# A change to a kernel

A Trainium2 kernel in Tile for eight cores. Each change is traced through the code before it is run; then its result is given, and at the end why.

## The inputs

From the reference program:

~~~python
kernel_name = 'mk_perceiver_d1_seqx_r2_feef65'
~~~

The reference program's inputs, by name, type and shape, before any split over the cores:

~~~text
x: bfloat16 [1, 256, 512]
ctx_1024: bfloat16 [1, 25088, 512]
L0_xattn_Wq_c: bfloat16 [512, 512]
L0_xattn_bq_c: bfloat16 [512]
L0_xattn_Wk_s: bfloat16 [512, 512]
L0_xattn_bk_s: bfloat16 [512]
L0_xattn_Wv_s: bfloat16 [512, 512]
L0_xattn_bv_s: bfloat16 [512]
L0_xattn_Wq_s: bfloat16 [512, 512]
L0_xattn_bq_s: bfloat16 [512]
L0_xattn_Wk_c: bfloat16 [512, 512]
L0_xattn_bk_c: bfloat16 [512]
L0_xattn_Wv_c: bfloat16 [512, 512]
L0_xattn_bv_c: bfloat16 [512]
L0_xattn_Wg: bfloat16 [512, 1024]
L0_xattn_bg: bfloat16 [512]
L0_attn_Wq: bfloat16 [512, 1024]
L0_attn_bq: bfloat16 [1024]
L0_attn_Wk: bfloat16 [512, 1024]
L0_attn_bk: bfloat16 [1024]
L0_attn_Wv: bfloat16 [512, 1024]
L0_attn_bv: bfloat16 [1024]
L0_attn_Wo: bfloat16 [1024, 512]
L0_ffn_gate_w: bfloat16 [512, 32]
L0_ffn_shared_gate_w: bfloat16 [512, 1024]
L0_ffn_shared_up_w: bfloat16 [512, 1024]
L0_ffn_shared_down_w: bfloat16 [1024, 512]
L0_ffn_routed_gate_w: bfloat16 [32, 512, 1024]
L0_ffn_routed_up_w: bfloat16 [32, 512, 1024]
L0_ffn_routed_down_w: bfloat16 [32, 1024, 512]
~~~

## The kernel

This version passes the check below.

~~~python
import numpy as np
import ml_dtypes
from contextlib import ExitStack
from concourse import mybir, bass
BF = mybir.dt.bfloat16
F32 = mybir.dt.float32
AF = mybir.ActivationFunctionType
ALU = mybir.AluOpType
AX = mybir.AxisListType
R8 = ("core_a", "core_b", "hbm")
GROUPS = [list(range(8))]
EPS = 1e-5
SC = 1.0 / float(np.sqrt(512.0))
def input_shard_spec():
    return {
        "ctx_1024": (None, R8, None),
        "L0_xattn_Wk_s": (None, R8),
        "L0_xattn_Wq_s": (None, R8),
        "L0_xattn_Wv_s": (R8, None),
        "L0_xattn_Wv_c": (R8, None),
        "L0_xattn_Wg": (R8, None),
        "L0_attn_Wq": (None, R8),
        "L0_attn_Wk": (None, R8),
        "L0_attn_Wv": (None, R8),
        "L0_attn_bq": (R8,),
        "L0_attn_bk": (R8,),
        "L0_attn_bv": (R8,),
        "L0_ffn_shared_gate_w": (None, R8),
        "L0_ffn_shared_up_w": (None, R8),
        "L0_ffn_shared_down_w": (R8, None),
        "L0_ffn_routed_gate_w": (R8, None, None),
        "L0_ffn_routed_up_w": (R8, None, None),
        "L0_ffn_routed_down_w": (R8, None, None),
    }
def _tables():
    p = np.arange(128)
    ident = np.eye(128)
    avg = np.full((128, 128), 1.0 / 512.0)
    neg = np.where(p[None, :] > p[:, None], -1e30, 0.0)
    upper = (p[:, None] < p[None, :]).astype(np.float64)
    ones = np.ones((128, 128))
    sel_o = (p[:, None] % 16 == np.arange(16)[None, :]).astype(np.float64)
    sel_f = np.concatenate(
        [(np.arange(32)[None, :] == 16 * a + p[:, None] % 16) for a in range(2)], 1
    ).astype(np.float64)
    pair = np.zeros((128, 32))
    pair[np.arange(64), np.arange(64) // 2] = 0.5
    irow = np.zeros((128, 32))
    irow[0] = 256.0 * (np.arange(32) - 64)
    tb = np.concatenate([avg, 0 * avg, neg, upper, ones, sel_o, sel_f, pair, irow], 1)
    s = np.arange(128)
    tf = np.zeros((8, 128, 160), np.float32)
    for r in range(8):
        tf[r, :, :128] = ((4 * r + s // 32) * 256 + s % 32 - 64 * 256)[None, :]
        tf[r, :, 128:] = (np.arange(32) - 64)[None, :]
    return ident.astype(ml_dtypes.bfloat16), tb.astype(ml_dtypes.bfloat16), tf
def kernel(tc, ins, outs):
    nc = tc.nc
    ident_np, tb_np, tf_np = _tables()
    ident_d = nc.inline_tensor(ident_np, name="c_ident")
    tb_d = nc.inline_tensor(tb_np, name="c_tb")
    tf_d = nc.inline_tensor(tf_np, name="c_tf")
    X = lambda n: ins["L0_xattn_" + n]
    A = lambda n: ins["L0_attn_" + n]
    Fw = lambda n: ins["L0_ffn_" + n]
    ctx_d = ins["ctx_1024"][0]
    x_d = ins["x"][0]
    es = ExitStack()
    sb = es.enter_context(tc.sbuf_pool(name="sb", bufs=1))
    ps = es.enter_context(tc.psum_pool(name="ps", bufs=1))
    ov = es.enter_context(tc.sbuf_pool(name="ov", bufs=1))
    BASE = {"1": 0, "2": 33280, "3": 33280 + 25600, "4": 33280 + 51200}
    LIM = {"1": 33280, "2": 25600, "3": 25600, "4": 16384}
    used = {}
    def T(shape, dt, name, reg=None):
        if reg is None:
            return sb.tile(shape, dt, name=name)
        size = int(np.prod(shape[1:])) * (4 if dt == F32 else 2)
        off = used.get(reg, 0)
        used[reg] = off + (size + 31) // 32 * 32
        assert used[reg] <= LIM[reg[0]], (reg, used[reg])
        return ov.tile(shape, dt, name=name, offset=BASE[reg[0]] + off)
    def acc(name, shape=(128, 512), dt=F32, tag="acc"):
        return ps.tile(list(shape), dt, name=name, tag=tag, bufs=2)
    def tpt(name, shape=(128, 1024), dt=BF):
        return ps.tile(list(shape), dt, name=name, tag="tp", bufs=2)
    def smt(name, shape, dt=F32):
        return ps.tile(list(shape), dt, name=name, tag="sm", bufs=2)
    chain = []
    def load(out, in_, throttle=0, after=None):
        i = nc.sync.dma_start(out=out, in_=in_)
        if after is not None:
            tc.add_manual_dep(
                i.ins,
                after.ins.name,
                mybir.DependencyInfo(mybir.DependencyClass.Sync, mybir.DependencyReason.DATA),
                reason="order",
            )
        if throttle and len(chain) >= throttle:
            tc.add_manual_dep(
                i.ins,
                chain[-throttle].ins.name,
                mybir.DependencyInfo(mybir.DependencyClass.Sync, mybir.DependencyReason.DATA),
                reason="throttle",
            )
        chain.append(i)
        return i
    def coll(o, i, stream, **kw):
        with tc.collective(replica_groups=GROUPS, shared_outs=[o], sems=1, stream=stream) as cc:
            inc = cc.remote_dma_broadcast_einops(o, i, remote_sem=cc.sems[0], **kw)
            cc.wait_inc(cc.sems[0], inc, acquire=[o])
    mm = nc.tensor.matmul
    V = nc.vector
    S = nc.scalar
    warm = T([128, 512], BF, "warm")
    V.memset(warm[:], 0.0)
    tiny = T([128, 1], F32, "tiny")
    epsc = T([128, 1], F32, "epsc")
    nc.gpsimd.memset(epsc[:], EPS)
    nc.scalar.preload_act_table_set("natural_log_exp_and_others")
    S.activation(out=tiny[:], in_=epsc[:], func=AF.Ln)
    es.enter_context(tc.manual_schedule(engines={mybir.EngineType.PE, mybir.EngineType.SP}))
    wps = smt("wps", (128, 512))
    for j in range(9):
        mm(wps[:], warm[:, 0:128], warm[:], start=True, stop=True)
    ident = T([128, 128], BF, "ident")
    x_sb = T([128, 2, 512], BF, "x_sb")
    wqc = T([128, 4, 512], BF, "wqc", "1")
    wkc = T([128, 4, 512], BF, "wkc", "1")
    ctxT = T([128, 4, 3136], BF, "ctxT", "1")
    ctx = T([128, 25, 512], BF, "ctx", "2")
    Ssb = T([128, 2, 3136], F32, "Ssb", "3")
    wks = T([128, 4, 64], BF, "wks")
    wqs = T([128, 4, 65], BF, "wqs")
    rows = T([4, 128], BF, "rows")
    rows2 = T([8, 128], BF, "rows2")
    brow = T([1, 3, 512], BF, "brow")
    tb = T([128, 784], BF, "tb")
    tf = T([128, 160], F32, "tf")
    x_own = T([32, 512], BF, "x_own")
    ctxr = T([64, 512], BF, "ctxr")
    wv = T([64, 2048], BF, "wv")
    xv = x_d.rearrange("(s a t) h -> a s t h", s=8, a=2)
    def load_ctx(p, after=None, throttle=0):
        load(
            ctx[:, 2 * p:2 * p + 2, :],
            ctx_d[0:3072, :].rearrange("(p a) h -> p a h", p=128)[:, 2 * p:2 * p + 2, :],
            throttle, after,
        )
    load(x_sb[:, 0, :], xv[0])
    load(wks[:], X("Wk_s").rearrange("(k p) c -> p k c", p=128))
    wqv = X("Wq_c").rearrange("(k p) c -> p k c", p=128)
    load(wqc[:, 0:2, :], wqv[:, 0:2, :])
    load(x_sb[:, 1, :], xv[1])
    load(ident[:], ident_d[:, :])
    load(wqc[:, 2:4, :], wqv[:, 2:4, :])
    load(rows[0:4, :], X("bq_c").rearrange("(k p) -> k p", p=128))
    load_ctx(0)
    load_ctx(1)
    load(wqs[:, :, 0:64], X("Wq_s").rearrange("(k p) c -> p k c", p=128))
    for off, b, n in ((0, X("bq_s"), 4), (4, A("bq"), 1), (5, A("bk"), 1), (6, A("bv"), 1)):
        load(rows2[off:off + n, :], b.rearrange("(k p) -> k p", p=128))
    avg = tb[:, 0:128]
    neg = tb[:, 128:384]
    upper = tb[:, 384:512]
    ones = tb[:, 512:640]
    sel_o = tb[:, 640:656]
    sel_f = tb[:, 656:720].rearrange("p (a c) -> p a c", a=2)
    pair = tb[:, 720:752]
    irow = tb[0:1, 752:784]
    def rsqrt(t, n):
        S.activation(out=t, in_=t, func=AF.Ln, bias=epsc[0:n])
        return S.activation(out=t, in_=t, func=AF.Exp, scale=-0.5)
    kz = [T([128, 256], BF, "kz%d" % h) for h in range(2)]
    nc.gpsimd.memset(kz[0][64:128, :], 0.0)
    nc.gpsimd.memset(kz[1][0:64, :], 0.0)
    def ln_tok(out, in_, tag):
        st = T([128, 6], F32, "st" + tag)
        mv = T([128, 2], F32, "mv" + tag)
        V.bn_stats(out=st[:], in_=in_)
        V.bn_aggr(out=mv[:], in_=st[:])
        rs = T([128, 1], F32, "rs" + tag)
        S.activation(out=rs[:], in_=mv[:, 1:2], func=AF.Ln, bias=epsc[:])
        S.activation(out=rs[:], in_=rs[:], func=AF.Exp, scale=-0.5)
        V.tensor_scalar(out=out, in0=in_, scalar1=mv[:, 0:1], scalar2=rs[:], op0=ALU.subtract, op1=ALU.mult)
    def fold(wa, wb, tag):
        n = 64 if tag == "q" else 65
        pt = smt("fa" + tag, (128, 4, n))
        for o in range(4):
            for h in range(4):
                mm(pt[:, h, :], wa[:, o, 128 * h:128 * h + 128], wb[:, o, :], start=(o == 0 and h == 0), stop=(o == 3 and h == 3))
        w = T([128, 4, n], BF, "fw" + tag)
        if tag == "q":
            S.copy(out=w[:], in_=pt[:])
        else:
            V.tensor_copy(out=w[:], in_=pt[:])
        return w
    xn = T([128, 2, 512], BF, "xn")
    xnT = T([128, 4, 256], BF, "xnT")
    cols = T([128, 16], F32, "cols")
    colb = T([128, 16], BF, "colb")
    vs0 = ExitStack()
    vs0.enter_context(tc.manual_schedule(engines={mybir.EngineType.DVE, mybir.EngineType.Activation}))
    st = [T([128, 6], F32, "stx%d" % a) for a in range(2)]
    mv = [T([128, 2], F32, "mvx%d" % a) for a in range(2)]
    rs = [T([128, 1], F32, "rsx%d" % a) for a in range(2)]
    def ln_stat(a):
        V.bn_stats(out=st[a][:], in_=x_sb[:, a, :])
        V.bn_aggr(out=mv[a][:], in_=st[a][:])
        S.activation(out=rs[a][:], in_=mv[a][:, 1:2], func=AF.Ln, bias=epsc[:])
        S.activation(out=rs[a][:], in_=rs[a][:], func=AF.Exp, scale=-0.5)
    def ln_apply(a):
        V.tensor_scalar(out=xn[:, a, :], in0=x_sb[:, a, :], scalar1=mv[a][:, 0:1], scalar2=rs[a][:], op0=ALU.subtract, op1=ALU.mult)
        tp = tpt("tpx%d" % a, (128, 4, 128))
        for k in range(4):
            nc.tensor.transpose(tp[:, k, :], xn[:, a, 128 * k:128 * k + 128], ident[:])
        V.tensor_copy(out=xnT[:, :, 128 * a:128 * a + 128], in_=tp[:])
    ln_stat(0)
    ln_stat(1)
    ln_apply(0)
    fa = fold(wqc, wks, "q")
    tpb = smt("tpb", (128, 4), BF)
    nc.tensor.transpose(tpb[:], rows[:, :], ident[0:4, 0:4])
    ln_apply(1)
    S.copy(out=colb[:, 0:4], in_=tpb[:])
    pb = smt("pbq", (64, 1))
    for o in range(4):
        mm(pb[:], wks[:, o, :], colb[:, o:o + 1], start=(o == 0), stop=(o == 3))
    bq = T([64, 1], F32, "bq")
    S.copy(out=bq[:], in_=pb[:])
    q_sl = T([64, 256], BF, "q_sl")
    QT = T([128, 4, 256], BF, "QT")
    for a in range(2):
        ha = slice(128 * a, 128 * a + 128)
        pq = acc("pq%d" % a, (64, 128))
        for k in range(4):
            mm(pq[:], fa[:, k, :], xnT[:, k, ha], start=(k == 0), stop=(k == 3))
        qi = V.tensor_scalar(out=q_sl[:, ha], in0=pq[:], scalar1=bq[:], scalar2=None, op0=ALU.add)
        coll(QT[:, :, ha], q_sl[:, ha], "q%d" % a, repeat="R (j k) q -> S (R j) k q", sizes=dict(k=4, j=16))
    vs0.close()
    mxc = T([128, 2, 7], F32, "mxc")
    lc = T([128, 2, 7], F32, "lc")
    nm = [T([128, 2], F32, "nm%d" % j) for j in range(2)]
    O = [acc("O%d" % a, tag="O") for a in range(2)]
    Pt = {}
    def perm(ap, k):
        return ap.rearrange("p (c k) -> p k c", k=4)[:, k]
    def width(c):
        return 512 if c < 6 else 64
    def do_T(p, eng):
        n2 = 2 if p < 12 else 1
        rowsn = 128 if p < 12 else 64
        tp = tpt("tpc%d" % p, (128, 2, 4, 128))
        for tt in range(n2):
            for k in range(4):
                nc.tensor.transpose(
                    tp[:, tt, k, 0:rowsn], perm(ctx[0:rowsn, 2 * p + tt, :], k), ident[0:rowsn, 0:rowsn]
                )
        if p < 12:
            o = ctxT[:, :, 256 * p:256 * p + 256].rearrange("p k (t c) -> p t k c", t=2)
            i = tp[:]
        else:
            o = ctxT[:, :, 3072:3136]
            i = tp[:, 0, :, 0:64]
        if eng == "a":
            S.copy(out=o, in_=i)
        else:
            V.tensor_copy(out=o, in_=i)
    def do_S(c, mid=()):
        w = width(c)
        for a in range(2):
            if a and mid:
                do_T(*mid)
            sp = acc("sc%d_%d" % (c, a))
            for k in range(4):
                mm(sp[:, 0:w], QT[:, k, 128 * a:128 * a + 128], ctxT[:, k, 512 * c:512 * c + w], start=(k == 0), stop=(k == 3))
            V.tensor_scalar(
                out=Ssb[:, a, 512 * c:512 * c + w], in0=sp[:, 0:w], scalar1=1.0, scalar2=-3e38,
                op0=ALU.mult, op1=ALU.max, accum_out=mxc[:, a, c:c + 1],
            )
    def do_max(j, c1):
        V.tensor_reduce(out=nm[j][:], in_=mxc[:, :, 0:c1], axis=AX.X, op=ALU.max)
        V.tensor_scalar(out=nm[j][:], in0=nm[j][:], scalar1=-SC, scalar2=None, op0=ALU.mult)
    def do_E(c, j):
        w = width(c)
        Pt[c] = sb.tile([128, 2, 512], BF, name="P%d" % c, tag="P", bufs=4)
        for a in range(2):
            S.activation(
                out=Pt[c][:, a, 0:w], in_=Ssb[:, a, 512 * c:512 * c + w], func=AF.Exp,
                bias=nm[j][:, a:a + 1], scale=SC, accum_out=lc[:, a, c:c + 1],
            )
    PTs = {}
    def do_P(c):
        nt = 4 if c < 6 else 1
        rowsn = min(128, width(c))
        tp = tpt("tpp%d" % c, (128, 4, 2, 128))
        for tt in range(nt):
            for a in range(2):
                nc.tensor.transpose(tp[0:rowsn, tt, a, :], Pt[c][:, a, 128 * tt:128 * tt + rowsn], ident[:])
        PT = sb.tile([128, 4, 256], BF, name="PT%d" % c, tag="PT", bufs=3)
        V.tensor_copy(
            out=PT[0:rowsn, 0:nt, :].rearrange("p t (a q) -> p t a q", a=2), in_=tp[0:rowsn, 0:nt]
        )
        PTs[c] = PT
    def do_V(c, start, stop):
        nt = 4 if c < 6 else 1
        rowsn = min(128, width(c))
        for a in range(2):
            for tt in range(nt):
                t = 4 * c + tt
                mm(O[a][:], PTs[c][0:rowsn, tt, 128 * a:128 * a + 128], ctx[0:rowsn, t, :], start=start and tt == 0, stop=stop and tt == nt - 1)
    do_T(0, "a")
    load_ctx(2, qi, 5)
    load_ctx(3, None, 5)
    load(wkc[:], X("Wk_c").rearrange("(k p) c -> p k c", p=128))
    load_ctx(4, None, 5)
    load(ctxr[:], ctx_d.rearrange("(i n) h -> i n h", n=98)[:, 48:50, :])
    for j, n in enumerate(["Wv_s", "Wv_c"]):
        load(wv[:, 512 * j:512 * j + 512], X(n)[:, :])
    load(wv[:, 1024:2048], X("Wg")[:, :])
    for p in range(5, 12):
        load_ctx(p, None, 5)
    load(ctx[0:64, 24, :], ctx_d[3072:3136, :])
    pid = nc.sync.partition_id()
    load(x_own[:], x_d[bass.ds(pid * 32, 32), :])
    load(tf[:], tf_d[bass.ds(pid, 1), :, :].rearrange("o p f -> (o p) f"))
    load(tb[:], tb_d[:, :])
    for j, n in enumerate(["bv_s", "bv_c", "bg"]):
        load(brow[:, j, :], X(n).rearrange("(o f) -> o f", o=1))
    awq = T([128, 4, 128], BF, "awq", "3b")
    awk = T([128, 4, 128], BF, "awk", "3b")
    awv = T([128, 4, 128], BF, "awv", "3b")
    gw = T([128, 4, 32], BF, "gw", "3b")
    wsg = T([128, 4, 128], BF, "wsg", "3b")
    wsu = T([128, 4, 128], BF, "wsu", "3b")
    wsd = T([128, 512], BF, "wsd", "3b")
    awo = T([128, 8, 512], BF, "awo", "3b")
    wg = [T([128, 4, 1024], BF, "wg%d" % e) for e in range(4)]
    wu = [T([128, 4, 1024], BF, "wu%d" % e, [None, "3b", "4b", "4b"][e]) for e in range(4)]
    wd = T([128, 4, 8, 512], BF, "wd", "1b")
    TH = 6
    GATES = [56, 19, 20]
    do_T(1, "v")
    tpb2 = smt("tpb2", (128, 8), BF)
    nc.tensor.transpose(tpb2[:, 0:7], rows2[0:7, :], ident[0:7, 0:7])
    V.tensor_copy(out=cols[:, 8:11], in_=tpb2[:, 4:7])
    V.tensor_copy(out=wqs[:, :, 64], in_=tpb2[:, 0:4])
    do_S(0)
    do_T(2, "a")
    do_T(3, "v")
    do_S(1, (4, "a"))
    fb = fold(wkc, wqs, "k")
    do_T(5, "v")
    pk = smt("pk", (65, 256))
    for k in range(4):
        mm(pk[:], fb[:, k, :], xnT[:, k, :], start=(k == 0), stop=(k == 3))
    k_sl = T([64, 256], BF, "k_sl")
    beta = T([65, 256], BF, "beta")
    V.tensor_copy(out=k_sl[:], in_=pk[0:64])
    V.tensor_copy(out=beta[64:65, :], in_=pk[64:65])
    KT2 = T([128, 4, 256], BF, "KT2")
    coll(KT2[:], k_sl[:], "k", repeat="R (j k) q -> S (R j) k q", sizes=dict(k=4, j=16))
    wvT = T([128, 1024], BF, "wvT")
    WT = T([128, 16, 512], BF, "WT", "4")
    tpw = smt("tpw", (128, 16, 64), BF)
    for j in range(16):
        nc.tensor.transpose(tpw[:, j, :], wv[:, 128 * j:128 * j + 128], ident[0:64, 0:64])
    V.tensor_copy(out=wvT[:], in_=tpw[:].rearrange("p j o -> p (j o)"))
    do_T(6, "a")
    crT = T([128, 4, 64], BF, "crT")
    tpr = smt("tpr", (128, 4, 64), BF)
    for k in range(4):
        nc.tensor.transpose(tpr[:, k, :], perm(ctxr[:, :], k), ident[0:64, 0:64])
    V.tensor_copy(out=crT[:], in_=tpr[:])
    for j in range(4):
        coll(
            WT[:, 4 * j:4 * j + 4, :], wvT[:, 256 * j:256 * j + 256].rearrange("p (j o) -> p j o", j=4),
            "w%d" % j, repeat="R p j o -> S p j (R o)",
        )
    late = []
    def later(out, in_):
        late.append((out, in_))
    def load_w(w, src, es_=range(4)):
        for e in es_:
            for k in range(4):
                for hf in range(2):
                    cs = slice(512 * hf, 512 * hf + 512)
                    later(w[e][:, k, cs], Fw(src)[e, 128 * k:128 * k + 128, cs])
    def issue(n, after=None):
        for j in range(n):
            load(late[0][0], late[0][1], TH, after if j == 0 else None)
            late.pop(0)
    load_w(wg, "routed_gate_w")
    load_w(wu, "routed_up_w", (0,))
    for t_, n in ((awq, "Wq"), (awk, "Wk"), (awv, "Wv")):
        later(t_[:], A(n).rearrange("(k p) c -> p k c", p=128))
    for j in range(4):
        later(awo[:, 2 * j:2 * j + 2, :], A("Wo").rearrange("(k p) c -> p k c", p=128)[:, 2 * j:2 * j + 2, :])
    later(gw[:], Fw("gate_w").rearrange("(k p) c -> p k c", p=128))
    later(wsg[:], Fw("shared_gate_w").rearrange("(k p) c -> p k c", p=128))
    later(wsu[:], Fw("shared_up_w").rearrange("(k p) c -> p k c", p=128))
    later(wsd[:], Fw("shared_down_w")[:, :])
    for e in range(4):
        for k in range(8):
            later(wd[:, e, k, :], Fw("routed_down_w")[e, 128 * k:128 * k + 128, :])
    load_w(wu, "routed_up_w", (1, 2, 3))
    issue(GATES[0])
    do_S(2, (7, "v"))
    do_max(0, 3)
    do_E(0, 0)
    do_T(8, "v")
    do_S(3, (9, "v"))
    do_E(1, 0)
    do_T(10, "v")
    do_S(4, (11, "v"))
    do_T(12, "v")
    do_E(2, 0)
    do_P(0)
    do_S(5)
    do_P(1)
    do_S(6)
    do_max(1, 7)
    dA = T([128, 2], F32, "dA")
    V.tensor_tensor(out=dA[:], in0=nm[1][:], in1=nm[0][:], op=ALU.subtract)
    S.activation(out=dA[:], in_=dA[:], func=AF.Exp)
    do_E(3, 1)
    do_V(0, True, False)
    vs = ExitStack()
    vs.enter_context(tc.manual_schedule(engines={mybir.EngineType.DVE, mybir.EngineType.Activation}))
    do_E(4, 1)
    do_P(2)
    do_V(1, False, False)
    do_V(2, False, True)
    do_E(5, 1)
    do_E(6, 1)
    OA = T([128, 2, 512], BF, "OA")
    V.tensor_scalar(out=OA[:, 0, :], in0=O[0][:], scalar1=dA[:, 0:1], scalar2=None, op0=ALU.mult)
    S.activation(out=OA[:, 1, :], in_=O[1][:], func=AF.Copy, scale=dA[:, 1:2])
    do_P(3)
    xoT = T([128, 4, 32], F32, "xoT")
    tpo = smt("tpo", (128, 4, 32), BF)
    for k in range(4):
        nc.tensor.transpose(tpo[:, k, :], x_own[:, 128 * k:128 * k + 128], ident[0:32, 0:32])
    V.tensor_copy(out=xoT[:], in_=tpo[:])
    ml = T([128, 9, 4], F32, "ml")
    mine = T([128, 4], F32, "mine")
    la = T([128, 2], F32, "la")
    V.tensor_reduce(out=la[:], in_=lc[:, :, 0:3], axis=AX.X, op=ALU.add)
    V.tensor_reduce(out=mine[:, 2:4], in_=lc[:, :, 3:7], axis=AX.X, op=ALU.add)
    V.tensor_copy(out=mine[:, 0:2], in_=nm[1][:])
    V.tensor_tensor(out=la[:], in0=la[:], in1=dA[:], op=ALU.mult)
    V.tensor_tensor(out=mine[:, 2:4], in0=mine[:, 2:4], in1=la[:], op=ALU.add)
    V.tensor_copy(out=ml[:, 8, :], in_=mine[:])
    coll(ml[:, 0:8, :], mine[:], "m", repeat="R p f -> S p R f")
    for a in range(2):
        mm(O[a][:], ident[:], OA[:, a, :], start=True, stop=False)
    do_P(4)
    do_V(3, False, False)
    s2 = smt("s2", (64, 256))
    for k in range(4):
        mm(s2[:], crT[:, k, :], KT2[:, k, :], start=(k == 0), stop=False)
    mm(s2[:], ones[64:65, 0:64], beta[64:65, :], start=False, stop=True)
    m2 = T([64, 1], F32, "m2")
    V.tensor_reduce(out=m2[:], in_=s2[:], axis=AX.X, op=ALU.max)
    V.tensor_scalar(out=m2[:], in0=m2[:], scalar1=-SC, scalar2=None, op0=ALU.mult)
    p2 = T([64, 256], BF, "p2")
    l2 = T([64, 1], F32, "l2")
    S.activation(out=p2[:], in_=s2[:], func=AF.Exp, bias=m2[:], scale=SC, accum_out=l2[:])
    V.reciprocal(out=l2[:], in_=l2[:])
    V.tensor_scalar(out=p2[:], in0=p2[:], scalar1=l2[:], scalar2=None, op0=ALU.mult)
    do_P(5)
    do_P(6)
    do_V(4, False, False)
    nM = T([128, 2], F32, "nM")
    V.tensor_reduce(out=nM[:], in_=ml[:, 0:8, 0:2].rearrange("p r f -> p f r"), axis=AX.X, op=ALU.min)
    fr = T([128, 9, 2], F32, "fr")
    V.tensor_tensor(out=fr[:], in0=nM[:].unsqueeze(1).to_broadcast([128, 9, 2]), in1=ml[:, :, 0:2], op=ALU.subtract)
    S.activation(out=fr[:], in_=fr[:], func=AF.Exp)
    lr = T([128, 8, 2], F32, "lr")
    V.tensor_tensor(out=lr[:], in0=fr[:, 0:8, :], in1=ml[:, 0:8, 2:4], op=ALU.mult)
    rl = T([128, 2], F32, "rl")
    V.tensor_reduce(out=rl[:], in_=lr[:].rearrange("p r f -> p f r"), axis=AX.X, op=ALU.add)
    V.reciprocal(out=rl[:], in_=rl[:])
    V.tensor_tensor(out=rl[:], in0=rl[:], in1=fr[:, 8, :], op=ALU.mult)
    do_V(6, False, False)
    pbar = smt("pbar", (128, 2, 32))
    for a in range(2):
        mm(pbar[:, a, :], p2[:, 128 * a:128 * a + 128], pair[0:64, :], start=True, stop=True)
    pbarb = T([128, 2, 32], BF, "pbarb")
    V.tensor_copy(out=pbarb[:], in_=pbar[:])
    px = smt("px", (128, 4, 32))
    for k in range(4):
        for a in range(2):
            mm(px[:, k, :], xn[:, a, 128 * k:128 * k + 128], pbarb[:, a, :], start=(a == 0), stop=(a == 1))
    pxb = T([128, 4, 32], BF, "pxb")
    V.tensor_copy(out=pxb[:], in_=px[:])
    do_V(5, False, True)
    Osend = OA
    V.tensor_scalar(out=Osend[:, 0, :], in0=O[0][:], scalar1=rl[:, 0:1], scalar2=None, op0=ALU.mult)
    oi = S.activation(out=Osend[:, 1, :], in_=O[1][:], func=AF.Copy, scale=rl[:, 1:2])
    Orecv = T([128, 2, 512], BF, "Orecv")
    for a in range(2):
        coll(Orecv[:, a, :], Osend[:, a, :], "o%d" % a, rearrange="R (S t) f -> S (R t) f", sizes=dict(t=16))
    issue(GATES[1], oi)
    junk = acc("junk", tag="O")
    def keep_warm(n):
        for _ in range(n):
            mm(junk[:], warm[:, 0:128], warm[:], start=True, stop=True)
    def wmm(out, j, ot, rhs, start, stop):
        mm(out[:, ot, :], WT[:, j, 128 * ot:128 * ot + 128], rhs, start=start, stop=stop)
    def bmm(out, b, ot, start, stop):
        mm(out[:, ot, :], brow[:, b, 128 * ot:128 * ot + 128], one32, start=start, stop=stop)
    one32 = ones[0:1, 0:32]
    sv = smt("sv", (128, 4, 32))
    for ot in range(4):
        for k in range(4):
            wmm(sv, 4 + k, ot, pxb[:, k, :], k == 0 and ot == 0, False)
        bmm(sv, 1, ot, False, ot == 3)
    s2c = T([128, 4, 32], F32, "s2c")
    s2cb = T([128, 4, 32], BF, "s2cb")
    V.tensor_copy(out=s2c[:], in_=sv[:])
    V.tensor_copy(out=s2cb[:], in_=sv[:])
    xbase = T([128, 4, 32], F32, "xbase")
    V.tensor_tensor(out=xbase[:], in0=s2c[:], in1=xoT[:], op=ALU.add)
    vs.close()
    cp = acc("cp", (128, 4, 32))
    for ot in range(4):
        bmm(cp, 0, ot, ot == 0, False)
    zp = acc("zp", (128, 4, 32))
    for ot in range(4):
        bmm(zp, 2, ot, ot == 0, False)
        for k in range(4):
            wmm(zp, 12 + k, ot, s2cb[:, k, :], False, False)
    op = smt("op", (128, 4, 2, 16))
    for a in range(2):
        for k in range(4):
            mm(op[:, k, a, :], Orecv[:, a, 128 * k:128 * k + 128], sel_o, start=(a == 0 and k == 0), stop=(a == 1 and k == 3))
    OT = T([128, 4, 32], BF, "OT")
    V.tensor_copy(out=OT[:], in_=op[:].rearrange("p k a t -> p k (a t)"))
    for ot in range(4):
        for k in range(4):
            wmm(cp, k, ot, OT[:, k, :], False, k == 3 and ot == 3)
    c2sb = T([128, 4, 32], BF, "c2sb")
    V.tensor_copy(out=c2sb[:], in_=cp[:])
    dlt = T([128, 4, 32], F32, "dlt")
    V.tensor_tensor(out=dlt[:], in0=cp[:], in1=s2c[:], op=ALU.subtract)
    for ot in range(4):
        for k in range(4):
            wmm(zp, 8 + k, ot, c2sb[:, k, :], False, k == 3 and ot == 3)
    th = T([128, 4, 32], F32, "th")
    S.activation(out=th[:], in_=zp[:], func=AF.Exp, scale=-1.0)
    S.activation(out=th[:], in_=th[:], func=AF.Ln, bias=1.0)
    S.activation(out=th[:], in_=th[:], func=AF.Exp, scale=-1.0)
    x1 = T([128, 4, 32], F32, "x1")
    V.tensor_tensor(out=x1[:], in0=th[:], in1=dlt[:], op=ALU.mult)
    V.tensor_tensor(out=x1[:], in0=x1[:], in1=xbase[:], op=ALU.add)
    last_exp = []
    lis = []
    def ln_T(src, tag):
        xs = T([128, 4, 2, 32], BF, "lx" + tag)
        V.tensor_copy(out=xs[:, :, 0, :], in_=src[:])
        S.activation(out=xs[:, :, 1, :], in_=src[:], func=AF.Square)
        lp = smt("lp" + tag, (128, 2, 32))
        keep_warm(4 if tag == "2" else 2)
        for k in range(4):
            mm(lp[:], avg, xs[:, k], start=(k == 0), stop=(k == 3))
        mean = T([128, 32], F32, "lm" + tag)
        V.tensor_copy(out=mean[:], in_=lp[:, 0, :])
        var = T([128, 32], F32, "lv" + tag)
        V.tensor_tensor(out=var[:], in0=mean[:], in1=mean[:], op=ALU.mult)
        V.tensor_tensor(out=var[:], in0=lp[:, 1, :], in1=var[:], op=ALU.subtract)
        V.tensor_scalar(out=var[:], in0=var[:], scalar1=0.0, scalar2=None, op0=ALU.max)
        last_exp.append(rsqrt(var[:], 128))
        xc = T([128, 4, 32], F32, "lc" + tag)
        bc = lambda t: t[:].unsqueeze(1).to_broadcast([128, 4, 32])
        V.tensor_tensor(out=xc[:], in0=src[:], in1=bc(mean), op=ALU.subtract)
        o = T([128, 4, 32], BF, "lo" + tag)
        li = V.tensor_tensor(out=o[:], in0=xc[:], in1=bc(var), op=ALU.mult)
        lis.append(li)
        g = T([128, 8, 4, 32], BF, "lg" + tag)
        coll(g[:].rearrange("p r k t -> p r (k t)"), o[:].rearrange("p k t -> p (k t)"), "n" + tag, repeat="R p f -> S p R f")
        return g
    X2 = ln_T(x1, "2")
    issue(GATES[2], lis[0])
    keep_warm(9)
    pak = acc("pak", (128, 256))
    for k in range(4):
        mm(pak[:], awk[:, k, :], X2[:, :, k, :], start=(k == 0), stop=(k == 3))
    paq = acc("paq", (128, 256))
    for k in range(4):
        mm(paq[:], awq[:, k, :], X2[:, :, k, :], start=(k == 0), stop=(k == 3))
    S.activation(out=kz[0][0:64, :], in_=pak[0:64], func=AF.Identity, bias=cols[0:64, 9:10])
    S.activation(out=kz[1][64:128, :], in_=pak[64:128], func=AF.Identity, bias=cols[64:128, 9:10])
    qT = T([128, 256], BF, "aq")
    V.tensor_scalar(out=qT[:], in0=paq[:], scalar1=cols[:, 8:9], scalar2=None, op0=ALU.add)
    vp = smt("vp", (128, 2, 128))
    def tok(out, X, k, rhs, start, stop):
        for r in range(4):
            mm(out[1](r), X[:, 4 * out[0] + r, k, :], rhs, start=start, stop=stop, tile_position=(0, 32 * r))
    for a in range(2):
        for k in range(4):
            tok((a, lambda r: vp[32 * r:32 * r + 32, a, :]), X2, k, awv[:, k, :], k == 0, k == 3)
    vb = T([128, 2, 128], BF, "vb")
    S.copy(out=vb[:], in_=vp[:])
    as0 = acc("as0", (128, 2, 128))
    as1 = acc("as1", (128, 2, 256))
    mm(as1[:], ident[:], neg.unsqueeze(1).to_broadcast([128, 2, 256]), start=True, stop=False)
    for h in range(2):
        mm(as0[:, h, :], qT[:, 0:128], kz[h][:, 0:128], start=(h == 0), stop=(h == 1))
    for h in range(2):
        mm(as1[:, h, :], qT[:, 128:256], kz[h][:], start=False, stop=(h == 1))
    am = T([128, 2, 2], F32, "am")
    al = T([128, 2, 2], F32, "al")
    ap0 = T([128, 2, 128], BF, "ap0", "2b")
    ap1 = T([128, 2, 256], BF, "ap1", "2b")
    apt = tpt("apt", (128, 2, 3, 128))
    keep_warm(7)
    apT = T([128, 2, 3, 128], BF, "apT", "2b")
    with tc.manual_schedule(engines={mybir.EngineType.DVE, mybir.EngineType.Activation}):
        for a, (sc, pr) in enumerate(((as0, ap0), (as1, ap1))):
            V.tensor_reduce(out=am[:, a, :], in_=sc[:], axis=AX.X, op=ALU.max)
            V.tensor_scalar(out=am[:, a, :], in0=am[:, a, :], scalar1=-0.125, scalar2=None, op0=ALU.mult)
            for h in range(2):
                S.activation(out=pr[:, h, :], in_=sc[:, h, :], func=AF.Exp, bias=am[:, a, h:h + 1], scale=0.125, accum_out=al[:, a, h:h + 1])
        for a, pr in enumerate((ap0, ap1)):
            V.reciprocal(out=al[:, a, :], in_=al[:, a, :])
            for h in range(2):
                V.tensor_scalar(out=pr[:, h, :], in0=pr[:, h, :], scalar1=al[:, a, h:h + 1], scalar2=None, op0=ALU.mult)
        for h in range(2):
            nc.tensor.transpose(apt[:, h, 0, :], ap0[:, h, :], ident[:])
        for h in range(2):
            for b in range(2):
                nc.tensor.transpose(apt[:, h, 1 + b, :], ap1[:, h, 128 * b:128 * b + 128], ident[:])
        V.tensor_copy(out=apT[:, 0], in_=apt[:, 0])
        V.tensor_copy(out=apT[:, 1], in_=apt[:, 1])
    ao = smt("ao", (128, 256))
    for h in range(2):
        lo = slice(64 * h, 64 * h + 64)
        mm(ao[lo, 0:128], vb[:, 0, lo], apT[:, h, 0, :], start=True, stop=True)
        mm(ao[lo, 128:256], vb[:, 0, lo], apT[:, h, 1, :], start=True, stop=False)
        mm(ao[lo, 128:256], vb[:, 1, lo], apT[:, h, 2, :], start=False, stop=True)
    aob = T([128, 256], BF, "aob")
    ai = V.tensor_scalar(out=aob[:], in0=ao[:], scalar1=cols[:, 10:11], scalar2=None, op0=ALU.add)
    aor = T([128, 8, 32], BF, "aor")
    coll(aor[:], aob[:], "a", rearrange="R p (S t) -> S p R t")
    issue(len(late), ai)
    keep_warm(4)
    yo = smt("yo", (128, 4, 32))
    for ot in range(4):
        for r in range(8):
            mm(yo[:, ot, :], awo[:, r, 128 * ot:128 * ot + 128], aor[:, r, :], start=(r == 0), stop=(r == 7))
    x2 = T([128, 4, 32], F32, "x2")
    V.tensor_tensor(out=x2[:], in0=yo[:], in1=x1[:], op=ALU.add)
    X3 = ln_T(x2, "3")
    pre = nc.scalar.preload_act_table_set("silu_and_others")
    tc.add_manual_dep(
        pre.ins, last_exp[-1].ins.name,
        mybir.DependencyInfo(mybir.DependencyClass.NoSync, mybir.DependencyReason.DATA), reason="order",
    )
    keep_warm(7)
    x2h = T([128, 4, 32], BF, "x2h")
    x2l = T([128, 4, 32], BF, "x2l")
    V.tensor_copy(out=x2h[:], in_=x2[:])
    V.tensor_tensor(out=x2l[:], in0=x2[:], in1=x2h[:], op=ALU.subtract)
    x2p = tpt("x2p", (64, 256), F32)
    for src, first in ((x2h, True), (x2l, False)):
        for hh in range(2):
            for q in range(2):
                mm(x2p[32 * hh:32 * hh + 32, 128 * q:128 * q + 128], src[:, 2 * hh + q, :], ident[:], start=first and q == 0, stop=not first and q == 1, tile_position=(0, 32 * hh))
    keep_warm(4)
    x2n = T([64, 256], F32, "x2n", "2b")
    S.copy(out=x2n[:], in_=x2p[:])
    vs2 = ExitStack()
    vs2.enter_context(tc.manual_schedule(engines={mybir.EngineType.DVE, mybir.EngineType.Activation}))
    lg = smt("lg", (128, 2, 32))
    for a in range(2):
        for k in range(4):
            tok((a, lambda r: lg[32 * r:32 * r + 32, a, :]), X3, k, gw[:, k, :], k == 0, k == 3)
    X3t = T([128, 2, 512], BF, "X3t", "2b")
    tp3 = [acc("tp3%d" % a, (128, 4, 128)) for a in range(2)]
    for a in range(2):
        for k in range(4):
            tok((a, lambda r: tp3[a][32 * r:32 * r + 32, k, :]), X3, k, ident[:], True, True)
    sgu = smt("sgu", (128, 2, 256))
    for k in range(4):
        mm(sgu[:, 0, :], wsg[:, k, :], X3[:, :, k, :], start=(k == 0), stop=(k == 3))
    b32 = lambda t: t[:].unsqueeze(2).to_broadcast([128, 2, 32])
    iot = tf[:, 128:160].unsqueeze(1).to_broadcast([128, 2, 32])
    rmx = T([128, 2], F32, "rmx")
    V.tensor_reduce(out=rmx[:], in_=lg[:], axis=AX.X, op=ALU.max)
    score = T([128, 2], F32, "score")
    S.activation(out=score[:], in_=rmx[:], func=AF.Tanh, scale=0.5)
    e1 = T([128, 2, 32], F32, "e1")
    for a in range(2):
        V.scalar_tensor_tensor(out=e1[:, a, :], in0=lg[:, a, :], scalar=rmx[:, a:a + 1], in1=tf[:, 128:160], op0=ALU.is_equal, op1=ALU.mult)
    V.tensor_scalar(out=score[:], in0=score[:], scalar1=0.5, scalar2=0.5, op0=ALU.mult, op1=ALU.add)
    for a in range(2):
        S.activation(out=X3t[:, a, :], in_=tp3[a][:].rearrange("p k c -> p (k c)"), func=AF.Copy, scale=score[:, a:a + 1])
    rmn = T([128, 2], F32, "rmn")
    V.tensor_reduce(out=rmn[:], in_=e1[:], axis=AX.X, op=ALU.min)
    oh = T([128, 2, 32], BF, "oh")
    V.tensor_tensor(out=oh[:], in0=iot, in1=b32(rmn), op=ALU.is_equal)
    cm = smt("cm", (128, 3, 32))
    mm(cm[:, 0, :], ones[0:1, :], irow, start=True, stop=False)
    mm(cm[:, 1, :], ones[0:1, :], irow, start=False, stop=False)
    mm(cm[:, 0, :], upper, oh[:, 0, :], start=False, stop=False)
    mm(cm[:, 1, :], ones, oh[:, 0, :], start=False, stop=False)
    mm(cm[:, 1, :], upper, oh[:, 1, :], start=False, stop=False)
    for a in range(2):
        mm(cm[:, 2, :], ones, oh[:, a, :], start=False, stop=(a == 1))
    for k in range(4):
        mm(sgu[:, 1, :], wsu[:, k, :], X3[:, :, k, :], start=(k == 0), stop=(k == 3))
    key = T([128, 2], F32, "key")
    for a in range(2):
        V.scalar_tensor_tensor(
            out=e1[:, a, :], in0=oh[:, a, :], scalar=1.0, in1=cm[:, a, :], op0=ALU.mult, op1=ALU.mult, accum_out=key[:, a:a + 1]
        )
    D01 = T([128, 2, 128], BF, "D01", "2b")
    for a in range(2):
        V.tensor_scalar(out=D01[:, a, :], in0=tf[:, 0:128], scalar1=key[:, a:a + 1], scalar2=None, op0=ALU.is_equal)
    cmax = T([128, 1], F32, "cmax")
    cint = T([128, 1], mybir.dt.int32, "cint")
    V.tensor_reduce(out=cmax[:], in_=cm[:, 2, :], axis=AX.X, op=ALU.max)
    V.tensor_scalar(out=cint[:], in0=cmax[:], scalar1=-1.0, scalar2=None, op0=ALU.add)
    V.tensor_scalar(out=cint[:], in0=cint[:], scalar1=5, scalar2=None, op0=ALU.arith_shift_right)
    XG = T([128, 4, 128], BF, "XG", "2b")
    xgs = [acc("xg", (128, 4, 128), tag="O"), acc("xg2", (128, 4, 128))]
    for a in range(2):
        for k in range(4):
            mm(xgs[k // 2][:, k, :], X3t[:, a, 128 * k:128 * k + 128], D01[:, a, :], start=(a == 0 and k % 2 == 0), stop=(a == 1 and k % 2 == 1))
    V.tensor_copy(out=XG[:, 0], in_=xgs[0][:, 0])
    V.tensor_copy(out=XG[:, 1], in_=xgs[0][:, 1])
    S.copy(out=XG[:, 2:4], in_=xgs[1][:, 2:4])
    dt_p = tpt("dtp", (128, 256))
    for a in range(2):
        nc.tensor.transpose(dt_p[:, 128 * a:128 * a + 128], D01[:, a, :], ident[:])
    DT = T([128, 256], BF, "DT")
    V.tensor_copy(
        out=DT[:].rearrange("p (a s t) -> p s a t", s=8, a=2), in_=dt_p[:].rearrange("p (s a t) -> p s a t", s=8, a=2)
    )
    ssil = T([128, 256], F32, "ssil")
    S.activation(out=ssil[:], in_=sgu[:, 0, :], func=AF.Silu)
    sact = T([128, 256], BF, "sact")
    nat = lambda t: t.rearrange("p (s a t) -> p s a t", s=8, a=2)
    prm = lambda t: t[:].rearrange("p (a s t) -> p s a t", s=8, a=2)
    V.tensor_tensor(out=prm(sact), in0=nat(ssil[:]), in1=nat(sgu[:, 1, :]), op=ALU.mult)
    AT = T([128, 8, 128], BF, "AT", "2b")
    Gt, Ut = {}, {}
    def gu(pt, w, c0, c1):
        n = c1 - c0
        for k in range(4):
            for e in range(4):
                mm(pt[32 * e:32 * e + 32, 0:n], XG[:, k, 32 * e:32 * e + 32], w[e][:, k, c0:c1], start=(k == 0), stop=(k == 3), tile_position=(0, 32 * e))
    act = T([128, 1024], BF, "act", "2b")
    sil = T([128, 1024], BF, "sil", "2b")
    def act_mul(U, c0, c1):
        V.tensor_tensor(out=act[:, c0:c1], in0=sil[:, c0:c1], in1=U[:, 0:c1 - c0], op=ALU.mult)
    def act_T(c0, c1, eng):
        n = (c1 - c0) // 128
        tp = tpt("tpa%d" % c0, (128, n, 128))
        for j in range(n):
            nc.tensor.transpose(tp[:, j, :], act[:, c0 + 128 * j:c0 + 128 * j + 128], ident[:])
        o = AT[:, c0 // 128:c1 // 128, :]
        if eng == "a":
            S.copy(out=o, in_=tp[:])
        else:
            V.tensor_copy(out=o, in_=tp[:])
    rv = nc.values_load(cint[0:1, 0:1], min_val=0, max_val=7)
    G0 = acc("G0")
    gu(G0, wg, 0, 512)
    S.activation(out=sil[:, 0:512], in_=G0[:], func=AF.Silu)
    U0 = acc("U0", tag="O")
    gu(U0, wu, 0, 512)
    act_mul(U0, 0, 512)
    G1 = acc("G1")
    gu(G1, wg, 512, 1024)
    S.activation(out=sil[:, 512:1024], in_=G1[:], func=AF.Silu)
    act_T(0, 512, "v")
    U1a = acc("U1a", tag="O")
    gu(U1a, wu, 512, 768)
    act_mul(U1a, 512, 768)
    U1b = acc("U1b", tag="O")
    gu(U1b, wu, 768, 1024)
    act_mul(U1b, 768, 1024)
    Y = [acc("Y%d" % h, (128, 256)) for h in range(2)]
    def down(h, its):
        for it in its:
            for e in range(4):
                mm(Y[h][32 * e:32 * e + 32, :], AT[:, it, 32 * e:32 * e + 32], wd[:, e, it, 256 * h:256 * h + 256], start=(it == 0), stop=(it == 7), tile_position=(0, 32 * e))
    down(0, range(4))
    act_T(512, 768, "a")
    down(1, range(4))
    act_T(768, 1024, "v")
    down(0, range(4, 6))
    down(1, range(4, 6))
    down(0, range(6, 8))
    down(1, range(6, 8))
    Yb = T([128, 512], BF, "Yb")
    S.copy(out=Yb[:, 0:256], in_=Y[0][:])
    V.tensor_copy(out=Yb[:, 256:512], in_=Y[1][:])
    FS = T([128, 2, 2, 256], BF, "FS", "2b")
    fps = [[acc("fp%d%d" % (h, a), (128, 256), tag=("O" if h == 0 else "tp")) for a in range(2)] for h in range(2)]
    for h in range(2):
        cs = slice(256 * h, 256 * h + 256)
        for a in range(2):
            mm(fps[h][a][:], sact[:, 128 * a:128 * a + 128], wsd[:, cs], start=True, stop=False)
    for h in range(2):
        cs = slice(256 * h, 256 * h + 256)
        for a in range(2):
            mm(fps[h][a][:], DT[:, 128 * a:128 * a + 128], Yb[:, cs], start=False, stop=True)
    for h in range(2):
        S.copy(out=FS[:, h, 0], in_=fps[h][0][:])
        V.tensor_copy(out=FS[:, h, 1], in_=fps[h][1][:])
    pick = lambda t, a: t[:, 128 * a:128 * a + 128]
    with tc.If(rv > 0):
        with tc.For_i(0, rv, 1):
            j = 1
            for a in range(2):
                V.tensor_scalar(out=key[:, a:a + 1], in0=key[:, a:a + 1], scalar1=-32.0, scalar2=None, op0=ALU.add)
                V.tensor_scalar(out=D01[:, a, :], in0=tf[:, 0:128], scalar1=key[:, a:a + 1], scalar2=None, op0=ALU.is_equal)
            xp = acc("xg_%d" % j, (128, 4, 128))
            for k in range(4):
                for a in range(2):
                    mm(xp[:, k, :], X3t[:, a, 128 * k:128 * k + 128], D01[:, a, :], start=(a == 0), stop=(a == 1))
            V.tensor_copy(out=XG[:], in_=xp[:])
            dp = tpt("dtp_%d" % j, (128, 256))
            for a in range(2):
                nc.tensor.transpose(pick(dp, a), D01[:, a, :], ident[:])
            V.tensor_copy(
                out=DT[:].rearrange("p (a s t) -> p s a t", s=8, a=2), in_=dp[:].rearrange("p (s a t) -> p s a t", s=8, a=2)
            )
            for i2 in range(2):
                G = acc("G_%d_%d" % (j, i2))
                U = acc("U_%d_%d" % (j, i2), tag="O")
                cs = slice(512 * i2, 512 * i2 + 512)
                gu(G, wg, 512 * i2, 512 * i2 + 512)
                gu(U, wu, 512 * i2, 512 * i2 + 512)
                S.activation(out=sil[:, cs], in_=G[:], func=AF.Silu)
                V.tensor_tensor(out=act[:, cs], in0=sil[:, cs], in1=U[:], op=ALU.mult)
                tp = tpt("tpa_%d_%d" % (j, i2), (128, 4, 128))
                for q in range(4):
                    nc.tensor.transpose(tp[:, q, :], act[:, 512 * i2 + 128 * q:512 * i2 + 128 * q + 128], ident[:])
                V.tensor_copy(out=AT[:, 4 * i2:4 * i2 + 4, :], in_=tp[:])
            Yx = acc("Y_%d" % j, tag="O")
            for it in range(8):
                for e in range(4):
                    mm(Yx[32 * e:32 * e + 32, :], AT[:, it, 32 * e:32 * e + 32], wd[:, e, it, :], start=(it == 0), stop=(it == 7), tile_position=(0, 32 * e))
            V.tensor_copy(out=Yb[:], in_=Yx[:])
            for a in range(2):
                fx = acc("fp_%d_%d" % (j, a))
                mm(fx[:], pick(DT, a), Yb[:], start=True, stop=True)
                V.tensor_tensor(out=FS[:, :, a, :], in0=FS[:, :, a, :], in1=fx[:].rearrange("p (h f) -> p h f", h=2), op=ALU.add)
    vs2.close()
    fall = T([64, 8, 256], BF, "fall", "2b")
    FR = T([128, 2, 512], BF, "FR", "2b")
    for h in range(2):
        coll(FR[:, h, :], FS[:, h].rearrange("p a h -> p (a h)"), "f%d" % h, rearrange="R (S t) f -> S (R t) f", sizes=dict(t=16))
    finb = T([64, 256], BF, "finb")
    junk2 = acc("junk2")
    for _ in range(8):
        mm(junk2[:, 0:256], warm[:, 0:128], warm[:, 0:256], start=True, stop=True)
    for h in range(2):
        ph = slice(32 * h, 32 * h + 32)
        fin = smt("fin%d" % h, (64, 256))
        for a in range(2):
            mm(fin[ph, :], sel_f[:, a, :], FR[:, h, 256 * a:256 * a + 256], start=(a == 0), stop=(a == 1), tile_position=(0, 32 * h))
        V.tensor_tensor(out=finb[ph], in0=fin[ph, :], in1=x2n[ph], op=ALU.add)
        coll(fall[ph], finb[ph], "z%d" % h, repeat="R p f -> S p R f")
    ov = outs[0][0].rearrange("(r t) (q f) -> q t r f", t=32, q=2)
    for q in range(2):
        nc.sync.dma_start(out=ov[q], in_=fall[32 * q:32 * q + 32])
    es.close()
~~~

## The check

Each version is built for the chip and then run in the instruction-level simulator with its race detector on. The run must end, and the outputs must be finite and agree with the reference within bounds. A version can fail by a data race, a semaphore race, a deadlock, NaN or inf, wrong values, a read of memory that it has not written, or a refusal by the build. The simulator fills memory that was never written with NaN and refuses most reads of bytes that still belong to an earlier tile. Tile gives a tile its slot at its first write; tiles of one tag take their slots in the order in which the code first writes them, while other ready work may be reordered; a deadlock over slots is found when the kernel is built.

## Change 1, to the kernel above

~~~diff
--- before.py
+++ after.py
@@ -148,18 +148,16 @@
             throttle, after,
         )
     load(x_sb[:, 0, :], xv[0])
+    load(x_sb[:, 1, :], xv[1])
     load(wks[:], X("Wk_s").rearrange("(k p) c -> p k c", p=128))
     wqv = X("Wq_c").rearrange("(k p) c -> p k c", p=128)
     load(wqc[:, 0:2, :], wqv[:, 0:2, :])
-    load(x_sb[:, 1, :], xv[1])
     load(ident[:], ident_d[:, :])
     load(wqc[:, 2:4, :], wqv[:, 2:4, :])
     load(rows[0:4, :], X("bq_c").rearrange("(k p) -> k p", p=128))
     load_ctx(0)
     load_ctx(1)
-    load(wqs[:, :, 0:64], X("Wq_s").rearrange("(k p) c -> p k c", p=128))
-    for off, b, n in ((0, X("bq_s"), 4), (4, A("bq"), 1), (5, A("bk"), 1), (6, A("bv"), 1)):
-        load(rows2[off:off + n, :], b.rearrange("(k p) -> k p", p=128))
+    load_ctx(2)
     avg = tb[:, 0:128]
     neg = tb[:, 128:384]
     upper = tb[:, 384:512]
@@ -183,18 +181,10 @@
         S.activation(out=rs[:], in_=mv[:, 1:2], func=AF.Ln, bias=epsc[:])
         S.activation(out=rs[:], in_=rs[:], func=AF.Exp, scale=-0.5)
         V.tensor_scalar(out=out, in0=in_, scalar1=mv[:, 0:1], scalar2=rs[:], op0=ALU.subtract, op1=ALU.mult)
-    def fold(wa, wb, tag):
-        n = 64 if tag == "q" else 65
-        pt = smt("fa" + tag, (128, 4, n))
-        for o in range(4):
+    def fold_mm(pt, wa, wb, os):
+        for o in os:
             for h in range(4):
                 mm(pt[:, h, :], wa[:, o, 128 * h:128 * h + 128], wb[:, o, :], start=(o == 0 and h == 0), stop=(o == 3 and h == 3))
-        w = T([128, 4, n], BF, "fw" + tag)
-        if tag == "q":
-            S.copy(out=w[:], in_=pt[:])
-        else:
-            V.tensor_copy(out=w[:], in_=pt[:])
-        return w
     xn = T([128, 2, 512], BF, "xn")
     xnT = T([128, 4, 256], BF, "xnT")
     cols = T([128, 16], F32, "cols")
@@ -211,6 +201,7 @@
         S.activation(out=rs[a][:], in_=rs[a][:], func=AF.Exp, scale=-0.5)
     def ln_apply(a):
         V.tensor_scalar(out=xn[:, a, :], in0=x_sb[:, a, :], scalar1=mv[a][:, 0:1], scalar2=rs[a][:], op0=ALU.subtract, op1=ALU.mult)
+    def xn_T(a):
         tp = tpt("tpx%d" % a, (128, 4, 128))
         for k in range(4):
             nc.tensor.transpose(tp[:, k, :], xn[:, a, 128 * k:128 * k + 128], ident[:])
@@ -218,11 +209,17 @@
     ln_stat(0)
     ln_stat(1)
     ln_apply(0)
-    fa = fold(wqc, wks, "q")
+    ln_apply(1)
+    faq = smt("faq", (128, 4, 64))
+    fold_mm(faq, wqc, wks, (0, 1))
+    xn_T(0)
     tpb = smt("tpb", (128, 4), BF)
     nc.tensor.transpose(tpb[:], rows[:, :], ident[0:4, 0:4])
-    ln_apply(1)
     S.copy(out=colb[:, 0:4], in_=tpb[:])
+    xn_T(1)
+    fold_mm(faq, wqc, wks, (2, 3))
+    fa = T([128, 4, 64], BF, "fwq")
+    S.copy(out=fa[:], in_=faq[:])
     pb = smt("pbq", (64, 1))
     for o in range(4):
         mm(pb[:], wks[:, o, :], colb[:, o:o + 1], start=(o == 0), stop=(o == 3))
@@ -309,16 +306,18 @@
             for tt in range(nt):
                 t = 4 * c + tt
                 mm(O[a][:], PTs[c][0:rowsn, tt, 128 * a:128 * a + 128], ctx[0:rowsn, t, :], start=start and tt == 0, stop=stop and tt == nt - 1)
-    do_T(0, "a")
-    load_ctx(2, qi, 5)
-    load_ctx(3, None, 5)
+    load_ctx(3, qi, 5)
+    load_ctx(4, None, 5)
+    load(wqs[:, :, 0:64], X("Wq_s").rearrange("(k p) c -> p k c", p=128))
+    for off, b, n in ((0, X("bq_s"), 4), (4, A("bq"), 1), (5, A("bk"), 1), (6, A("bv"), 1)):
+        load(rows2[off:off + n, :], b.rearrange("(k p) -> k p", p=128))
+    load_ctx(5, None, 5)
     load(wkc[:], X("Wk_c").rearrange("(k p) c -> p k c", p=128))
-    load_ctx(4, None, 5)
     load(ctxr[:], ctx_d.rearrange("(i n) h -> i n h", n=98)[:, 48:50, :])
     for j, n in enumerate(["Wv_s", "Wv_c"]):
         load(wv[:, 512 * j:512 * j + 512], X(n)[:, :])
     load(wv[:, 1024:2048], X("Wg")[:, :])
-    for p in range(5, 12):
+    for p in range(6, 12):
         load_ctx(p, None, 5)
     load(ctx[0:64, 24, :], ctx_d[3072:3136, :])
     pid = nc.sync.partition_id()
@@ -341,15 +340,18 @@
     TH = 6
     GATES = [56, 19, 20]
     do_T(1, "v")
+    do_S(0)
+    do_T(2, "a")
+    do_T(3, "v")
+    do_S(1, (4, "a"))
     tpb2 = smt("tpb2", (128, 8), BF)
     nc.tensor.transpose(tpb2[:, 0:7], rows2[0:7, :], ident[0:7, 0:7])
     V.tensor_copy(out=cols[:, 8:11], in_=tpb2[:, 4:7])
     V.tensor_copy(out=wqs[:, :, 64], in_=tpb2[:, 0:4])
-    do_S(0)
-    do_T(2, "a")
-    do_T(3, "v")
-    do_S(1, (4, "a"))
-    fb = fold(wkc, wqs, "k")
+    fak = smt("fak", (128, 4, 65))
+    fold_mm(fak, wkc, wqs, range(4))
+    fb = T([128, 4, 65], BF, "fwk")
+    V.tensor_copy(out=fb[:], in_=fak[:])
     do_T(5, "v")
     pk = smt("pk", (65, 256))
     for k in range(4):
~~~

### Trace

1. Inventory of the diff, in order.
 - Load hunk: `x_sb[:, 1, :]` moves up, `load_ctx(2)` joins the early loads, and the `wqs` and `rows2` loads leave.
 - `fold` becomes `fold_mm(pt, wa, wb, os)`, without the tile or the copy.
 - `ln_apply` is split into `ln_apply` and `xn_T`.
 - The q fold is cut into `(0, 1)` and `(2, 3)` around `xn_T(0)`, the `tpb` transpose and `xn_T(1)`. It uses tags "sm" and "tp".
 - The hunk after `do_V` reorders the ctx, `wqs`, `rows2` and `wkc` loads and removes the line `do_T(0, "a")`.
 - The last hunk moves `tpb2` and its two copies behind `do_S(1, (4, "a"))` and spells out the k fold as `fak` and `fb`.

2. Loads. Does each context pair still have exactly one load? `load_ctx(0)`, `(1)` and `(2)` come early, then 3, 4, 5, then `range(6, 12)`, which gives 6 to 11. Tile 24 has its own line. That makes 0 to 11 once each, so no gap or duplicate arises. The `throttle` of 5 is met by a chain already longer than 5 at `load_ctx(3, qi, 5)`; it waits on an earlier chain member, which cannot form a cycle. The `after` on `qi` names an instruction already created, and none of its inputs is loaded behind it: `x_sb`, `wks`, `wqc`, `ident` and `rows` all precede.

3. Moved `wqs` and `rows2`. Who reads them before the new load lines? `tpb2`'s transpose reads `rows2[0:7, :]`, and the k fold reads `wqs`; both stand in the last hunk, after the loads. The early `tpb` reads `rows`, a different tile. Column 64 of `wqs` comes from the `V.tensor_copy` out of `tpb2`, still ahead of `fold_mm(fak, wkc, wqs, range(4))`. The names are all bound first.

4. Split q fold, run by hand. `faq` is (128, 4, 64) F32, 1024 bytes, inside one bank. At o=0, h=0 start is true, clearing the bits of the bank; h=1..3 find clear bits and overwrite. At o=1 the products are added. Between the halves, PE writes tiles of tag "tp" and the second "sm" slot, `tpb`. Could their flags clear the bits of `faq`? The Trainium skill's PSUM page limits the clearing to one 2 KiB bank, and each live tile has its own bank. At o=2 and o=3 accumulation therefore continues, and o=3, h=3 stops.

5. Slots of "sm", `bufs=2`: `wps` first, then `faq`, then `tpb` taking the slot of `wps`, then `pbq`. `wps` has no reader and is done with its ninth matmul. `pbq` needs `tpb` or `faq` free; `faq`'s reader `S.copy(out=fa[:], in_=faq[:])` is issued before, after o=3. On the Activation queue the order is Ln/Exp pairs, the `colb` copy, the `fa` copy, the `bq` copy; on PE it is fold 0-1, `xn_T(0)`, `tpb`, `xn_T(1)`, fold 2-3, `pbq`. Each wait points back. On DVE: stats 0, stats 1, apply 0, apply 1, then the two `xnT` copies, whose transposes need the applies. No cycle appears.

6. k fold. `fak` is (128, 4, 65) F32, 1040 bytes, one bank; `fb` is [128, 4, 65] BF, the shape the old function returned for "k". `tpb2` is released by its two DVE copies before `fak` and `pk` pass through the two slots. The operands keep their engines and memories.

7. The removed `do_T(0, "a")`. Is it placed anywhere else? Added lines that call `do_T` are `do_T(2, "a")`, `do_T(3, "v")` and, through `mid`, `(4, "a")`. The remaining calls in the kernel are 1, 5, 6, 7 (mid), 8, 9 (mid), 10, 11 (mid), 12. The hunk headers leave no hidden change: the fifth hunk ends at an offset of -3, and the next begins at 309 against 306, also -3. No call has p = 0.

8. What did p = 0 write? In `do_T`, for p < 12, `o = ctxT[:, :, 256 * p:256 * p + 256]`. With p = 0 that is columns 0 to 255 of all four k planes. p = 1 writes 256 to 511, p = 2 writes 512 to 767, p = 11 writes 2816 to 3071, p = 12 writes 3072 to 3135. Nothing else writes `ctxT`, and neither a memset nor a DMA targets it.

9. Who reads these columns? `do_S(0)` has w = 512 and takes `ctxT[:, k, 512 * c:512 * c + w]`, so columns 0 to 511, for a = 0 and 1 and k = 0..3. Half of that moving operand has no writer. `do_S(1)` reads 512 to 1023, supplied by p = 2 and 3; a middle case, `do_S(3)`, reads 1536 to 2047, supplied by 6 and 7; `do_S(6)` reads 3072 to 3135. Only c = 0 is broken.

10. Could those bytes hold something finite? `ctxT` lies in region "1" at offset 8192, after `wqc` and `wkc` at 4096 bytes each. The other tile placed over it is `wd` in "1b", whose loads are issued at `issue(len(late), ai)`, long after. So at `do_S(0)` the bytes are as the simulator filled them, never written. The first matmul with k = 0, a = 0 meets them on every core and every schedule.

11. Consequences, for the ranking between letters. If the read were let through, the PSUM tile `sc0_0` would get 256 bad columns, which would go to `Ssb` and on into `do_E(0, 0)`. NaN on the way would be a symptom; its first cause is a matmul operand that was never written.

12. Weighing. The load order, the split fold, the slots and the flags hold. The lost transposition of context pair 0 is certain on every schedule and precedes any output. The forecast is a read of unwritten memory at `do_S(0)`, with NaN in the scores as the alternative label for the same fault.

Verdict before the run: it reads memory that it has not written, or goes out of bounds (chance of passing: 2 in 100).

### Result

The version read memory that it had not written, or went out of bounds.

~~~text
concourse.bass_interp.WorkerFailure: Worker process crashed during simulation: 2 (exit code 1), 3 (exit code 1), 5 (exit code 1), 6 (exit code 1), 7 (exit code 1), 8 (exit code 1)
Worker 2 raised RuntimeError: Attempt to read data for sbuf tensor ctxT_126 (id: 13) accessed memory that's partially uninitialized
(The other workers' errors are in this exception's `raised`, and on stderr.)
~~~

## Trying a fix

Step 7 found it, with steps 8 to 10: the `ctxT_126` that the message calls partially uninitialized is the destination of the deleted `do_T(0, "a")`. A repair has to write those columns before `do_S(0)`; the call's old place, ahead of the later loads, does so and leaves the reordering alone.

~~~diff
--- before.py
+++ after.py
@@ -307,4 +307,5 @@
                 t = 4 * c + tt
                 mm(O[a][:], PTs[c][0:rowsn, tt, 128 * a:128 * a + 128], ctx[0:rowsn, t, :], start=start and tt == 0, stop=stop and tt == nt - 1)
+    do_T(0, "a")
     load_ctx(3, qi, 5)
     load_ctx(4, None, 5)
~~~

Columns 0 to 255 of `ctxT` regain their writer ahead of `do_S(0)`, and `load_ctx(0)` is issued early, so the transposes have their input. `tpc0` follows `tpx0` and `tpx1` in tag "tp", whose copies are already in the code. Region and slot totals stay as in the passing kernel. The remaining risk is a fault later in the run, in the reordered loads or the k fold, that the early stop hid; steps 2 to 6 make that unlikely. Chance of passing: 93 in 100.

The patched version passed the check.

The pass confirms that the missing transposition was the only fault the check meets in the change, and that the reordered loads and split folds hold together, though no run tested one alone; the patched version was not run on a chip. This is a cure: it undoes only the deletion and adds no ordering edge by hand. The line before `do_T(1, "v")` would also precede `do_S(0)`.

## Why change 1 failed

The deciding rule, from the statement of the check, is that memory must be written before it is read; half of an operand left unwritten is enough to break it. Before the change, `do_T(0, "a")` wrote these columns ahead of `do_S(0)`.

A chip would be harmed too, though not run. By the code, garbage scores would enter the maxima and, through `do_E(0, 0)`, the softmax.

The trace in hindsight. The forecast was right. Steps 7 to 9 decided it.

Step 7 is false in "the fifth hunk ends at an offset of -3, and the next begins at 309 against 306": the hunk at 309 against 306 is itself the fifth, and the fourth ends at -3.

Step 10 is false about `wd` in "whose loads are issued at `issue(len(late), ai)`". Of 107 late loads, `wd` holds places 52 to 83; `GATES` issues 56, 19 and 20, so all `wd` loads go out by the third gate and the last call issues 12 `wu` loads. The first gate still stands after `do_S(0)`, so the finding survives.

The patched version keeps the reordered loads and split fold, so the closings of steps 2 to 6 agree with its pass.

To carry over. When a change reorders loads and calls around a tile filled piece by piece, list the pieces written by the surviving calls and compare the pieces written before each read with the columns it takes.
